# A change to a kernel

A Trainium2 kernel in raw Bass. Each change is traced through the code before it is run; then its result is given, and at the end why.

## The inputs

From the reference program:

~~~python
kernel_name = 'mk_flamingo_gated_d2_seqx_r4_6a0ac6'
~~~

The reference program's inputs, by name, type and shape:

~~~text
x: float32 [8, 512, 256]
ctx_1024: float32 [8, 512, 256]
mask_Bx1xS2_if1: int32 [8, 1, 512]
g_xattn: float32 [2]
g_ffn: float32 [2]
L0_xattn_wq: float32 [256, 256]
L0_xattn_bq: float32 [256]
L0_xattn_wk: float32 [256, 256]
L0_xattn_bk: float32 [256]
L0_xattn_wv: float32 [256, 256]
L0_xattn_bv: float32 [256]
L0_xattn_wo: float32 [256, 256]
L0_xattn_bo: float32 [256]
L0_ffn_wg: float32 [256, 8]
L0_ffn_fc1_w: float32 [8, 1024, 256]
L0_ffn_fc1_b: float32 [8, 1024]
L0_ffn_fc2_w: float32 [8, 1024, 256]
L0_ffn_fc2_b: float32 [8, 256]
L0_ffn_ln_gamma: float32 [256]
L0_ffn_ln_beta: float32 [256]
L1_xattn_q_map: float32 [256, 256]
L1_xattn_k_map: float32 [256, 256]
L1_xattn_v_map: float32 [256, 256]
L1_xattn_output_map: float32 [256, 256]
L1_ffn_weight: float32 [256, 256]
L1_ffn_bias: float32 [256]
~~~

## The kernel

This version passes the check below. Parts that the changes do not touch are left out, as marked.

~~~python
from contextlib import ExitStack
import concourse.bass as bass
from concourse import mybir
F32 = mybir.dt.float32
BF16 = mybir.dt.bfloat16
F32R = mybir.dt.float32r
I32 = mybir.dt.int32
ACT = mybir.ActivationFunctionType
ALU = mybir.AluOpType
AX = mybir.AxisListType
ds = bass.ds
P = 128
B, SEQ, D = 8, 512, 256
TPB = SEQ // P
NT = B * TPB
N = B * SEQ
KD = D // P
H, DH = 16, 16
G, HG = 4, 4
E, FF = 8, 1024
# ... lines 21 to 26 left out
TILES = CHUNK // P
# ... lines 28 to 68 left out
        self.sem, self.k = sem, 0
# ... lines 70 to 72 left out
def build(nc, a, out, stop=99):
    ctx = ExitStack()
    with ctx:
        S = Shared()
        S.nc, S.a, S.out, S.w = nc, a, out, {}
        S.sem = lambda name: ctx.enter_context(nc.semaphore(name))
        S.stage_sems, S.sems_ctx = [], ExitStack()
        def sb(name, shape, dt=F32):
            return ctx.enter_context(nc.sbuf_tensor(name, shape, dt))
# ... lines 82 to 84 left out
        S.X = sb("X", [P, NT, D])
        S.BIG = sb("BIG", [P, NT, D])
        S.ident = sb("ident", [P, P])
        S.identb = sb("identb", [P, P], BF16)
        S.onesb = sb("onesb", [P, P], BF16)
        S.triu = sb("triu", [P, P], BF16)
        S.rank8 = sb("rank8", [P, E])
        S.half = sb("half", [P, TPB])
        S.tg = sb("tg", [P, 4])
        S.w0 = sb("w0", [P, 4, KD, D])
# ... lines 95 to 98 left out
        S.w["wg"] = sb("wg", [P, KD, E])
# ... lines 100 to 103 left out
        S.b1T = sb("b1T", [P, E * KF])
        S.idx = sb("idx", [P, 2, NT])
        S.gate = sb("gate", [P, 2, NT])
        S.logit = sb("logit", [P, NT, E])
        S.slot_get = sb("slot_get", [P, SLOTS], I32)
        S.slot_put = sb("slot_put", [P, SLOTS], I32)
        S.amax = sb("amax", [P, B])
        S.wscale, S.wrscale = sb("wscale", [P, 1]), sb("wrscale", [P, 1])
        S.wquant = sb("wquant", [P, KD, D], BF16)
        S.qs = [dram(f"qs{l}", (H, 2, DH, N)) for l in range(2)]
        S.ks = [dram(f"ks{l}", (H, 2, DH, N)) for l in range(2)]
        S.key_centre = [dram(f"key_centre{l}", (8, N)) for l in range(2)]
        S.query_centre = dram("query_centre", (8, SEQ))
        S.outs = [dram(f"outs{l}", (B * G, HG, 32, SEQ)) for l in range(2)]
        S.normed = dram("normed", (N, D))
        S.ytok = dram("ytok", (E * CAP + 2 * N, D))
# ... lines 120 to 135 left out
    for sem in S.stage_sems:
        e.sem_clear(sem)
    S.stage_sems = []
# ... lines 139 to 152 left out
class Norm:
    def __init__(self, S, sb, sem, n="", sets=2):
        self.S, self.sets = S, sets
# ... lines 156 to 161 left out
    def stats(self, e, b, j, src):
        if past(b * TPB):
            e.wait_ge(self.agg, b * TPB)
        for t in range(TPB):
            e.bn_stats(self.stats6[:, t, :], src[:, t, :]).then_inc(self.stated, 1)
        if past((b + 1) * TPB):
            e.wait_ge(self.stated, (b + 1) * TPB)
        for t in range(TPB):
            e.bn_aggr(self.mv[j][:, t, :], self.stats6[:, t, :]).then_inc(self.agg, 1)
# ... lines 171 to 187 left out
        self.shifted = sem("shifted")
# ... lines 189 to 195 left out
    def activate(self, e, b, src, dst):
        j = b % 2
        e.wait_ge(self.shifted, 2 * b + 2)
        for t in range(TPB):
            e.activation(dst[:, t, :], src[:, t, :], ACT.Identity, bias=self.shift[j][:, t:t + 1],
                         scale=self.rstd[j][:, t:t + 1]).then_inc(self.normed, 1)
    def wait(self, e, b):
        if past((b + 1) * TPB):
            e.wait_ge(self.normed, (b + 1) * TPB)
# ... lines 205 to 216 left out
        self.S, self.l, self.ctx = S, l, ExitStack()
        sb = lambda name, shape, dt=F32: self.ctx.enter_context(S.nc.sbuf_tensor(f"i{l}_{name}", shape, dt))
# ... lines 219 to 225 left out
        self.room = sb("room", [P, 8, KD * SEQ])
        self.blank = S.sem(f"i{l}_blank")
        self.ld = [S.sem(f"i{l}_ld{j}") for j in range(EARLY_GROUPS)]
# ... lines 229 to 275 left out
class Ahead:
    def __init__(self, inputs, banks, sem):
        self.inputs, self.banks = inputs, banks
        self.made, self.taken, self.parted, self.turned, self.moved = (
            sem(f"ahead_{x}") for x in ("made", "taken", "parted", "turned", "moved"))
# ... lines 281 to 290 left out
    def turn(self, e):
        halves, whole = max_halves(self.inputs.nparts[0]), max_whole(self.inputs.nmax[0])
        e.wait_ge(self.taken, UNITS)
        e.tensor_copy(halves[:, :, 0, :], whole).then_inc(self.parted, 1)
        e.wait_ge(self.parted, 1)
        e.tensor_tensor(halves[:, :, 1, :], whole, halves[:, :, 0, :], ALU.subtract).then_inc(self.parted, 1)
        e.wait_ge(self.parted, 2)
        e.transpose(self.inputs.nT[0][:, :], self.inputs.nparts[0][:, :].bitcast(F32)).then_inc(self.turned, 1)
# ... lines 299 to 316 left out
        out, src = moves[m]
# ... lines 318 to 326 left out
class Projection:
    def __init__(self, sem, name, dst, full, parts, stored, steps=1):
        self.name, self.dst, self.full, self.parts, self.stored, self.steps = name, dst, full, parts, stored, steps
        self.depth = len(parts)
        self.done, self.taken, self.high, self.low = (sem(f"{x}_{name}") for x in ("done", "taken", "high", "low"))
    def cut_high(self, e, b, evictions):
        e.wait_ge(self.taken, (b + 1) * evictions)
        if b >= self.depth:
            e.wait_ge(self.stored[b % self.depth], 64 * (b // self.depth))
        e.activation(self.parts[b % self.depth][HI], self.full[:, :, :], ACT.Copy).then_inc(self.high, 1)
    def cut_low(self, e, b):
        hi, lo = self.parts[b % self.depth]
        e.wait_ge(self.high, b + 1)
        e.tensor_tensor(lo, self.full[:, :, :], hi, ALU.subtract).then_inc(self.low, 1)
# ... lines 341 to 354 left out
def project_values(e, out, w, src, which=range(TPB)):
# ... lines 356 to 367 left out
def project(S):
    nc, a = S.nc, S.a
    S.values = values = Values(S, 0)
    S.inputs = inputs = Inputs(S, 0)
    ctx, sb, ps, sem = scope(S, "p")
    with ctx:
        cT = [sb(f"cT{p}", [P, KD, SEQ], F32R) for p in ("hi", "lo")]
        hn = S.BIG[:, 2 * TPB:3 * TPB, :]
        hT = [sb(f"hT{p}", [P, KD, SEQ], F32R) for p in ("hi", "lo")]
# ... lines 377 to 384 left out
        nb = Norm(S, sb, sem)
        nb.use_shift(sb, sem)
# ... lines 387 to 389 left out
        pC, pH = ps("pC", [P, KD, SEQ]), ps("pH", [P, KD, SEQ])
        pJ = [ps(f"pJ{j}", [P, KD, SEQ]) for j in range(2)]
        ahead = Ahead(inputs, (pC, pH), sem)
        one, counted = sem("one"), sem("counted")
        S.ld_c, S.ld_x = [sem(f"first_c{j}") for j in range(2)], [sem(f"ld_x{j}") for j in range(3)]
        S.ld_m, S.ld_small = [sem(f"ld_m{j}") for j in range(2)], sem("ld_small")
# ... lines 396 to 399 left out
        ld, st = sem("ld"), sem("st")
# ... lines 401 to 420 left out
        with nc.Block() as block:
            @block.sync
            def _(e):
# ... lines 424 to 450 left out
                for b in range(B):
# ... lines 452 to 463 left out
                    if b == 1:
                        for w, src in (("wq1", "L1_xattn_q_map"), ("wk1", "L1_xattn_k_map"),
                                       ("wv1", "L1_xattn_v_map"), ("wo1", "L1_xattn_output_map"), ("wg", "L0_ffn_wg")):
                            e.dma_start(S.w[w][:, :, :], a[src].rearrange("(k p) o -> p k o", p=P)).then_inc(ld, 16)
                        for w, src in (("gamma_b", "L0_ffn_ln_gamma"), ("beta_b", "L0_ffn_ln_beta"), ("fb_b", "L1_ffn_bias")):
                            e.dma_start(S.w[w][:, :], a[src].rearrange("(o n) -> o n", o=1).broadcast_to([P, D])).then_inc(ld, 16)
# ... lines 470 to 473 left out
                e.wait_ge(ld, 16 * 8)
            @block.tensor
            def _(e):
                def turn_context(b):
                    if b > B - ROUNDS_AHEAD:
                        e.wait_ge(ahead.taken, 2 * (b - B + ROUNDS_AHEAD) - 1)
# ... lines 480 to 485 left out
                    turn(e, S, pC, context_buffer(S, b)).then_inc(turned_c, 1)
                def turn_tokens(b):
                    nb.wait(e, b)
                    if b:
                        e.wait_ge(low_h, b)
                    if b > B - ROUNDS_AHEAD:
                        e.wait_ge(ahead.taken, 2 * (b - B + ROUNDS_AHEAD))
                    turn(e, S, pH, hn).then_inc(turned_h, 1)
# ... lines 494 to 506 left out
                for b in range(B):
# ... lines 508 to 530 left out
                    e.wait_ge(k0.taken, (b + 1) * KD)
                    project_heads(e, q0_bank(b), w["q0"], hT).then_inc(q0.done, 1)
# ... lines 533 to 537 left out
                e.transpose(pb, b1raw[:, :], S.ident[0:E * KF, 0:E * KF]).then_inc(tr, 1)
# ... lines 539 to 569 left out
            def _(e):
                load_weight(e, 2, "L0_xattn_wv", ld_raw["v0"])
                load_weight(e, 0, "L0_xattn_wq", ld_raw["q0"])
                def high_weight(n, j):
                    e.wait_ge(tr, n + 1)
                    if j == "v0":
                        e.activation(w[j][HI], columns(pw[j]), ACT.Copy).then_inc(whi, 1)
                    else:
                        e.activation(dims_first(w[j][HI], True), dims_first(columns(pw[j]), False), ACT.Copy,
                                     scale=0.25 if j == "q0" else 1.0).then_inc(whi, 1)
                def high_context(b):
# ... lines 581 to 583 left out
                    e.activation(cT[HI][:, :, :], pC[:, :, :], ACT.Copy).then_inc(high_c, 1)
                def high_tokens(b):
# ... lines 586 to 588 left out
                    e.activation(hT[HI][:, :, :], pH[:, :, :], ACT.Copy).then_inc(high_h, 1)
                def normalise(b):
                    if b:
                        e.wait_ge(turned_h, b)
                    nb.activate(e, b, S.X[:, tiles(b), :], hn)
# ... lines 594 to 605 left out
                e.activation(bq4[:, :], S.w["bq"][:, :], ACT.Copy, scale=0.25).then_inc(one, 1)
                e.wait_ge(one, 1)
                normalise(0)
                for b in range(B):
# ... lines 610 to 614 left out
                    e.activation(values.of(b), by_head(as_tokens(v0_bank(b))), ACT.Copy).then_inc(v_taken, 1)
# ... lines 616 to 620 left out
                e.activation(S.tg[:, :], gl[:, :], ACT.Tanh).then_inc(ev, 1)
                e.wait_ge(tr, 5)
                e.activation(S.w["wo0"], columns(pw["o0"]), ACT.Copy).then_inc(ev, 1)
                e.activation(S.b1T[:, :], pb, ACT.Copy).then_inc(ev, 1)
# ... lines 625 to 627 left out
            def _(e):
                def mask(b):
                    e.wait_ge(S.ld_m[b % 2], 16 * (b // 2 + 1))
                    if b:
                        e.wait_ge(k0.taken, b * KD)
                    e.tensor_scalar(mb[:, :], mask_buffer(S, b), 0.0, None, ALU.not_equal).then_inc(mke, 1)
                def stats(b):
                    e.wait_ge(S.ld_x[b if b < 2 else b // 4 * 2], 16 if b < 2 else 32)
                    if b >= 2:
                        e.wait_ge(nb.shifted, 2 * b - 2)
                        nb.wait(e, b - 2)
                    nb.stats(e, b, b % 2, S.X[:, tiles(b), :])
                def low_queries(b):
                    hi, lo = q0.parts[b % 2]
                    for t in range(KD):
                        e.wait_ge(q0.high, b * KD + t + 1)
                        e.scalar_tensor_tensor(out=lo[:, t, :], in0=q0_bank(b)[:, t, :], scalar=bq4[:, t:t + 1], in1=hi[:, t, :],
                                               op0=ALU.add, op1=ALU.subtract).then_inc(q0.low, 1)
# ... lines 646 to 648 left out
                def low_tokens(b):
                    e.wait_ge(high_h, b + 1)
                    e.tensor_tensor(hT[LO][:, :, :], pH[:, :, :], hT[HI][:, :, :], ALU.subtract).then_inc(low_h, 1)
# ... lines 652 to 668 left out
                e.tensor_scalar(mf[:, 0, :], mi, 0.0, -1.0, ALU.not_equal, ALU.add).then_inc(c.up(), 1)
# ... lines 670 to 683 left out
                for b in range(B):
# ... lines 685 to 691 left out
                    for t in range(KD):
                        e.scalar_tensor_tensor(out=k0.full[:, t, :], in0=k0_bank(b)[:, t, :], scalar=S.w["bk"][:, t:t + 1],
                                               in1=mb[:, :], op0=ALU.add, op1=ALU.mult).then_inc(k0.taken, 1)
# ... lines 695 to 709 left out
                ahead.turn(e)
# ... lines 711 to 714 left out
                e.tensor_tensor(S.w["bo_b"][:, :], S.w["bo_b"][:, :], pv, ALU.add).then_inc(widened, 1)
def out_rows(S, b, g):
    r, kd = (g % 2) * HALF, g // 2
    return S.BIG[r:r + HALF, b * TPB + kd * KD:b * TPB + (kd + 1) * KD, :].rearrange("p t d -> p (t d)")
def attended(S, b, k, t):
    return S.BIG[:, b * TPB + k * KD:b * TPB + (k + 1) * KD, :].rearrange("p t d -> p (t d)")[:, t * P:(t + 1) * P]
EARLY_BATCHES = 6
SCALED_AHEAD = 3
EARLY, LATE = range(2)
class Division:
    ROWS = slice(0, EARLY_BATCHES * H), slice(EARLY_BATCHES * H, B * H)
    def __init__(self, S, l):
        self.S, self.ctx = S, ExitStack()
        sb = lambda name, shape, dt=F32: self.ctx.enter_context(S.nc.sbuf_tensor(f"d{l}_{name}", shape, dt))
# ... lines 729 to 737 left out
    def invert(self, e, part):
        batches = (EARLY_BATCHES, B - EARLY_BATCHES)[part]
        e.wait_ge(self.back[part], 2 * 16 * G * batches)
        e.reciprocal(self.rec[self.ROWS[part], :], self.den[self.ROWS[part], :]).then_inc(self.inverted, 1)
    def cut_high(self, e, part):
        e.wait_ge(self.inverted, part + 1)
        e.activation(self.parts[HI][self.ROWS[part], :], self.rec[self.ROWS[part], :], ACT.Copy).then_inc(self.high, 1)
# ... lines 745 to 747 left out
    def cut_low(self, e, part):
        rows = self.ROWS[part]
        e.wait_ge(self.high, part + 1)
        e.tensor_tensor(self.parts[LO][rows, :], self.rec[rows, :], self.parts[HI][rows, :], ALU.subtract).then_inc(self.low, 1)
    def scale(self, e, src, b, k):
        rows = self.S.BIG[:, b * TPB + k * KD:b * TPB + (k + 1) * KD, :].rearrange("p t d -> p (t d)")
        e.wait_ge(self.spread, b * KD + k + 1)
        e.tensor_tensor(rows, rows, src[:, :], ALU.mult).then_inc(self.scaled, 1)
# ... lines 756 to 767 left out
def attention(S, l):
    nc = S.nc
    S.division = division = Division(S, l)
    ctx, sb, ps, sem = scope(S, f"a{l}")
# ... lines 772 to 774 left out
    with ctx:
        inputs = S.inputs
# ... lines 777 to 779 left out
        pexp = [inputs.room[:, 2 * t:2 * t + 2, :].rearrange("p a (k t) -> p (a k) t", k=KD) for t in range(TPB)]
        nmax, nparts, nT = inputs.nmax, inputs.nparts, inputs.nT
        osb = [sb(f"osb{j}", [P, SEQ]) for j in range(2)]
        ring = ps("ring", [P, BANKS, SEQ])
        pout = ps("pout", [P, SEQ])
# ... lines 785 to 790 left out
        ld_first = inputs.ld + [sem(f"ld_first{j}") for j in range(EARLY_GROUPS, G)]
        ld = [sem(f"ld{j}", keep=True) for j in range(G)]
        mrow = [sem(f"mrow{j}") for j in range(G)]
        maxed, reduced, cut, nturned = (sem(x) for x in ("maxed", "reduced", "cut", "nturned"))
        scored, exped, summed, taken = (sem(x) for x in ("scored", "exped", "summed", "taken"))
# ... lines 796 to 807 left out
        def loaded(e, n):
            if n < G:
                e.wait_ge(ld_first[n], 16 * LOADS)
            else:
                e.wait_ge(ld[n % G], 16 * LOADS * (n // G))
        with nc.Block() as block:
            @block.sync
            def _(e):
# ... lines 816 to 821 left out
                def store_outputs(n):
                    e.wait_ge(taken, n + 1)
                    e.dma_start(S.outs[l][n, :, :, :], osb[n % 2][:, :]).then_inc(oput[n % 2], 16)
                def load_outputs(n):
                    back = division.back[EARLY if n // G < EARLY_BATCHES else LATE]
                    e.wait_ge(oput[n % 2], 16 * (n // 2 + 1))
                    e.dma_start(out_rows(S, n // G, n % G), S.outs[l][n, :, 0:DH, :]).then_inc(back, 16)
                    e.dma_start(division.den[n * HG:(n + 1) * HG, :], S.outs[l][n, :, DH, :]).then_inc(back, 16)
# ... lines 830 to 848 left out
            def _(e):
                def load(n):
                    e.wait_ge(scored, (n - G + 1) * U)
                    load_group(S, l, e, n, q[n % G], k[n % G], ld[n % G], range(LOADS))
# ... lines 853 to 855 left out
                division.make_pick(e)
                if l == 0:
                    e.tensor_scalar(S.w["bo_b"][:, :], S.w["bo_b"][:, :], S.tg[:, 0:1], None, ALU.mult).then_inc(biased, 1)
                    e.wait_ge(biased, 1)
                inputs.wait_stored(e)
                for n in range(NG):
                    if n + G < NG:
                        load(n + G)
                    if l == 0 and n % G == 1:
                        x = S.X[:, tiles(n // G), :]
                        e.tensor_tensor(x, x, over_tiles(S.w["bo_b"]), ALU.add).then_inc(added, 1)
# ... lines 867 to 870 left out
            def _(e):
# ... lines 872 to 885 left out
                def values(n, t, half):
                    b, g = n // G, n % G
                    if t == 0 and half == 0 and n:
                        e.wait_ge(taken, n)
# ... lines 890 to 897 left out
                for n in range(NG):
                    for i in range(U):
# ... lines 900 to 905 left out
                        elif s == PAIRED:
                            e.wait_ge(exped, 2 * s - 3)
                        elif s == PAIRED + 1:
# ... lines 909 to 919 left out
                        elif n and i < VALUE_LAG - 1:
# ... lines 921 to 924 left out
                for b in range(SCALED_AHEAD):
                    for kd in range(KD):
                        division.spread_rows(e, spread_bank(b, kd), b, kd)
            @block.scalar
            def _(e):
                def take_outputs(n):
# ... lines 931 to 933 left out
                    e.activation(osb[n % 2][:, :], pout[:, :], ACT.Copy).then_inc(taken, 1)
# ... lines 935 to 947 left out
            def _(e):
# ... lines 949 to 968 left out
                def quantise_weight():
# ... lines 970 to 986 left out
                    e.wait_ge(c.sem, c.k)
                    e.tensor_tensor(wa[:, :, :], wv[:, :, :], wm[:, :, :], ALU.add).then_inc(c.up(), 1)
                    e.wait_ge(c.sem, c.k)
                    e.tensor_tensor(S.wquant[:, :, :], wa[:, :, :], wm[:, :, :], ALU.subtract).then_inc(c.up(), 1)
                e.memset(pout[:, :], 0.0).then_inc(clear, 1)
                for m in range(AHEAD, NG * U):
                    reduce(m)
                    if m % U == U - 1:
                        turn_maxima(m // U)
                if l == 1:
                    quantise_weight()
                division.invert(e, EARLY)
                division.copy_high(e, EARLY)
                division.cut_low(e, EARLY)
                for b in range(SCALED_AHEAD):
                    for kd in range(KD):
                        division.scale(e, spread_bank(b, kd), b, kd)
def tiles(b):
    return ds(b * TPB, TPB)
def turn(e, S, out, src):
    for k in range(KD):
        for t in range(TPB):
            last = e.transpose(out[:, k, t * P:(t + 1) * P], src[:, t, k * P:(k + 1) * P], S.ident[:, :])
    return last
def apply_weight(e, out, srcT, w):
    for t in range(TPB):
        for k in range(KD):
            last = e.matmul(out[:, t, :], srcT[:, k, t * P:(t + 1) * P], w[:, k, :], start=(k == 0), stop=(k == KD - 1))
    return last
def over_tiles(v, n=TPB):
    return v[:, :].rearrange("p (o d) -> p o d", o=1).broadcast_to([P, n, D])
def output_product(e, S, out, b, w):
    for t in range(TPB):
        for k in range(KD):
            last = e.matmul(out[:, t, :], attended(S, b, k, t), w[:, k, :], start=(k == 0), stop=(k == KD - 1))
    return last
def route(S):
# ... lines 1024 to 1039 stand in the diff
                def spread(b, k):
                    e.wait_ge(division.scaled, b * KD + k)
                    division.spread_rows(e, pD, b, k)
                def output(b):
                    e.wait_ge(division.scaled, (b + 1) * KD)
                    if b >= 2:
                        e.wait_ge(upd, b - 1)
# ... lines 1047 to 1060 stand in the diff
                output(2)
                spread(SCALED_AHEAD, 1)
                for b in range(B):
                    if b + SCALED_AHEAD + 1 < B:
                        spread(b + SCALED_AHEAD + 1, 0)
                    turn_normed(b)
                    if b + SCALED_AHEAD < B:
# ... lines 1068 to 1088 stand in the diff
                for b in range(B):
                    e.dma_start(S.ytok[E * CAP + b * ZROWS * P:E * CAP + (b + 1) * ZROWS * P, :].rearrange("(p r) d -> p r d", p=P),
                                zeros[:, :, :]).then_inc(cleared, 16)
                for b in range(B):
                    nb.wait(e, b)
                    e.dma_start(S.normed[b * SEQ:(b + 1) * SEQ, :].rearrange("(t p) d -> p t d", p=P),
                                S.BIG[:, tiles(b), :]).then_inc(kept, 16)
                e.wait_ge(cleared, 16 * B)
                e.wait_ge(kept, 16 * B)
            @block.gpsimd
            def _(e):
                e.memset(zeros[:, :, :], 0.0).then_inc(zeroed, 1)
                for b in range(B):
# ... lines 1102 to 1129 stand in the diff
def place(S):
    nc = S.nc
    ctx, sb, ps, sem = scope(S, "l")
    QUARTERS, QT = 4, NT // 2
    sem = lambda name, keep=True: S.sem(f"l_{name}")
    S.fc = ExpertWeights(S)
    with ctx:
        S.onehot = sb("onehot", [P, 2 * E, NT], BF16)
        tot = sb("tot", [P, 2 * E, NT])
        scan = [S.w[w][:, :, :].rearrange("p k (x t) -> p (k x) t", t=NT) for w in ("wq0", "wk0")]
        loc = sb("loc", [P, 2 * E, NT])
        mine = sb("mine", [P, 2 * E, NT])
        sel, keep, at, t2, t3, c0, c1, place_of, key = (sb(x, [P, 2, NT]) for x in (
            "sel", "keep", "at", "t2", "t3", "c0", "c1", "place_of", "key"))
        count, countb, partition = sb("count", [P, P]), sb("countb", [P, P], BF16), sb("partition", [P, 1])
        unused, other = sb("unused", [P, SLOTS]), sb("other", [P, 3 * NT])
        held, lost, second, spare, token = (sb(x, [P, SLOTS]) for x in ("held", "lost", "second", "spare", "token"))
        c0_hot = [sb(f"c0_hot{j}", [P, QT, P], BF16) for j in range(2)]
        key_hot = [sb(f"key_hot{j}", [P, QT, 2, SLOTS], BF16) for j in range(2)]
        S.fc.first_raw(sb("raw_first", [P, KF, D]))
        lmax, lsum, rsum, gs, gc, gr = (sb(x, [P, NT]) for x in ("lmax", "lsum", "rsum", "gs", "gc", "gr"))
        less, ex, score, is_top, rank = (sb(x, [P, NT, E]) for x in ("less", "ex", "score", "is_top", "rank"))
        top, topr = sb("top", [P, 2, NT]), sb("topr", [P, 2, NT])
        pC, pT = ps("pC", [P, 2 * E, NT]), ps("pT", [P, 2 * E, NT])
        pS = ps("pS", [P, 2, SLOTS])
        mm, ramps, vc, exd, chosen, scaled, marked, built, slotted = (sem(x) for x in (
            "mm", "ramps", "vc", "exd", "chosen", "scaled", "marked", "built", "slotted"))
        with nc.Block() as block:
            @block.tensor
            def _(e):
                e.wait_ge(chosen, 1)
                flat = S.onehot[:, :, :].rearrange("p e t -> p (e t)")
                e.matmul(pC[:, :, :].rearrange("p e t -> p (e t)"), S.triu[:, :], flat, start=True, stop=True).then_inc(mm, 1)
                e.matmul(pT[:, :, :].rearrange("p e t -> p (e t)"), S.onesb[:, :], flat, start=True, stop=True).then_inc(mm, 1)
                for qq in range(QUARTERS):
                    S.fc.turn_fc1(e, 0, 0, qq)
                    e.wait_ge(built, qq + 1)
                    for m in range(QT):
# ... lines 1168 to 1184 left out
            def _(e):
                c = Chain(vc)
                each_expert = lambda v: v.rearrange("p (t o) -> p t o", o=1).broadcast_to([P, NT, E])
                e.tensor_reduce(lmax[:, :], S.logit[:, :, :], AX.X, ALU.max).then_inc(c.up(), 1)
                e.wait_ge(c.sem, c.k)
                e.tensor_tensor(less[:, :, :], S.logit[:, :, :], each_expert(lmax[:, :]), ALU.subtract).then_inc(c.up(), 1)
                e.wait_ge(exd, 1)
                e.tensor_reduce(lsum[:, :], ex[:, :, :], AX.X, ALU.add).then_inc(c.up(), 1)
# ... lines 1193 to 1197 left out
                for kk in range(2):
                    e.tensor_reduce(top[:, kk, :], score[:, :, :], AX.X, ALU.max).then_inc(c.up(), 1)
# ... lines 1200 to 1202 left out
                    ranks = S.rank8[:, :].rearrange("p (o x) -> p o x", o=1).broadcast_to([P, NT, E])
                    e.tensor_tensor(rank[:, :, :], is_top[:, :, :], ranks, ALU.mult).then_inc(c.up(), 1)
                    e.wait_ge(c.sem, c.k)
                    e.tensor_reduce(topr[:, kk, :], rank[:, :, :], AX.X, ALU.max).then_inc(c.up(), 1)
# ... lines 1207 to 1209 left out
                    ins = e.tensor_copy(S.onehot[:, kk * E:(kk + 1) * E, :].rearrange("p x t -> p t x"), is_top[:, :, :])
                    if kk == 0:
                        ins.then_inc(c.up(), 1)
                        e.scalar_tensor_tensor(out=score[:, :, :], in0=is_top[:, :, :], scalar=-2.0, in1=score[:, :, :],
                                                     op0=ALU.mult, op1=ALU.add).then_inc(c.up(), 1)
# ... lines 1215 to 1217 left out
                e.tensor_scalar(S.idx[:, :, :], topr[:, :, :], -1.0, float(E), ALU.mult, ALU.add).then_inc(c.up(), 1)
                e.tensor_tensor(gs[:, :], top[:, 0, :], top[:, 1, :], ALU.add).then_inc(c.up(), 1)
# ... lines 1220 to 1224 left out
                e.tensor_tensor(S.gate[:, :, :], top[:, :, :],
                                      gr[:, :].rearrange("p (o t) -> p o t", o=1).broadcast_to([P, 2, NT]), ALU.mult).then_inc(c.up(), 1)
# ... lines 1227 to 1231 left out
                for n, d in enumerate((1, 2, 4, 8, 16)):
                    dst = scan[n % 2]
                    e.tensor_tensor(dst[:, :, d:NT], src[:, :, d:NT], src[:, :, 0:NT - d], ALU.add).then_inc(c.up(), 1)
# ... lines 1235 to 1239 left out
                e.tensor_tensor(mine[:, :, :], loc[:, :, :], pC[:, :, :], ALU.add).then_inc(c.up(), 1)
                e.wait_ge(c.sem, c.k)
                e.tensor_tensor(mine[:, E:2 * E, :], mine[:, E:2 * E, :],
                                      src[:, 0:E, NT - 1:NT].broadcast_to([P, E, NT]), ALU.add).then_inc(c.up(), 1)
# ... lines 1244 to 1246 left out
                for kk in range(2):
                    e.tensor_reduce(sel[:, kk, :], loc[:, kk * E:(kk + 1) * E, :].rearrange("p x t -> p t x"), AX.X, ALU.add).then_inc(c.up(), 1)
                e.wait_ge(c.sem, c.k)
                e.tensor_scalar(at[:, :, :], sel[:, :, :], -1.0, None, ALU.add).then_inc(c.up(), 1)
                e.wait_ge(c.sem, c.k)
                e.tensor_scalar(t2[:, :, :], at[:, :, :], 1.0 / P, -(P - 1) / (2.0 * P), ALU.mult, ALU.add).then_inc(c.up(), 1)
                e.tensor_scalar(keep[:, :, :], at[:, :, :], float(CAP), None, ALU.is_lt).then_inc(c.up(), 1)
                e.wait_ge(c.sem, c.k)
                e.tensor_scalar(t3[:, :, :], t2[:, :, :], 1.5 * 2.0 ** 23, None, ALU.add).then_inc(c.up(), 1)
                e.wait_ge(c.sem, c.k)
                e.tensor_scalar(c1[:, :, :], t3[:, :, :], -1.5 * 2.0 ** 23, None, ALU.add).then_inc(c.up(), 1)
                e.wait_ge(c.sem, c.k)
                e.scalar_tensor_tensor(out=c0[:, :, :], in0=c1[:, :, :], scalar=-float(P), in1=at[:, :, :],
                                       op0=ALU.mult, op1=ALU.add).then_inc(c.up(), 1)
                e.scalar_tensor_tensor(out=place_of[:, :, :], in0=S.idx[:, :, :], scalar=float(CAP // P), in1=c1[:, :, :],
                                       op0=ALU.mult, op1=ALU.add).then_inc(c.up(), 1)
                e.wait_ge(c.sem, c.k)
                e.scalar_tensor_tensor(out=key[:, :, :], in0=place_of[:, :, :], scalar=1.0, in1=keep[:, :, :],
                                       op0=ALU.add, op1=ALU.mult).then_inc(c.up(), 1)
                e.wait_ge(ramps, 5)
                e.wait_ge(c.sem, c.k)
                for qq in range(QUARTERS):
# ... lines 1269 to 1271 left out
                    for m in range(QT):
                        t = qq % 2 * QT + m
                        e.tensor_scalar(c0_hot[j][:, m, :], countb[:, :], c0[:, kk, t:t + 1], None, ALU.is_equal).then_inc(marked, 1)
                        e.tensor_scalar(key_hot[j][:, m, 0, :], countb[:, 1:SLOTS + 1], key[:, kk, t:t + 1],
                                        float(kk * NT + t + 1), ALU.is_equal, ALU.mult).then_inc(marked, 1)
# ... lines 1277 to 1284 left out
                e.scalar_tensor_tensor(out=token[:, :], in0=held[:, :], scalar=float(P), in1=pS[:, 1, :],
                                       op0=ALU.mult, op1=ALU.add).then_inc(c.up(), 1)
                e.scalar_tensor_tensor(out=lost[:, :], in0=held[:, :], scalar=0.0, in1=other[:, 0:SLOTS],
                                       op0=ALU.is_equal, op1=ALU.mult).then_inc(c.up(), 1)
                e.tensor_scalar(second[:, :], held[:, :], float(NT), -float(N), ALU.is_gt, ALU.mult).then_inc(c.up(), 1)
# ... lines 1290 to 1292 left out
                e.tensor_tensor(lost[:, :], lost[:, :], second[:, :], ALU.add).then_inc(c.up(), 1)
                e.scalar_tensor_tensor(out=S.slot_put[:, :], in0=token[:, :], scalar=float(E * CAP - P), in1=spare[:, :],
                                       op0=ALU.add, op1=ALU.add).then_inc(c.up(), 1)
                e.wait_ge(c.sem, c.k)
                e.scalar_tensor_tensor(out=S.slot_get[:, :], in0=token[:, :], scalar=-float(P), in1=lost[:, :],
                                       op0=ALU.add, op1=ALU.add).then_inc(c.up(), 1)
            @block.gpsimd
            def _(e):
# ... lines 1301 to 1304 left out
                e.iota(unused[:, :], pattern=[[P, SLOTS]], base=P - E * CAP, channel_multiplier=1,
                       allow_small_or_imprecise_dtypes=True).then_inc(ramps, 1)
                e.iota(other[:, :], pattern=[[0, 3], [P, NT]], base=P, channel_multiplier=1,
# ... lines 1308 to 1311 left out
                for w in ("gamma_b", "beta_b"):
                    e.tensor_scalar(S.w[w][:, :], S.w[w][:, :], S.tg[:, 2:3], None, ALU.mult).then_inc(scaled, 1)
# ... lines 1314 to 1316 left out
    S.sems_ctx = ExitStack()
class ExpertWeights:
    GROUPS = 4
    def __init__(self, S):
        self.S, self.ctx = S, ExitStack()
        sb = lambda name, shape, dt=F32: self.ctx.enter_context(S.nc.sbuf_tensor(f"fc_{name}", shape, dt))
# ... lines 1323 to 1326 left out
        self.turned = self.ctx.enter_context(S.nc.psum_tensor("fc_turned", [P, 4, P], F32))
# ... lines 1328 to 1343 left out
    def turn_fc1(self, e, n, x, w):
# ... lines 1345 to 1350 left out
        for j in range(4):
            last = e.transpose(self.turned[:, j, :], self.raw_fc1(n)[:, j0 + j, k * P:(k + 1) * P], self.S.ident[:, :])
        last.then_inc(self.trw, 1)
    def take_fc1(self, e, n, x, w):
# ... lines 1355 to 1357 left out
        cut(e, self.w1T[x][HI][:, k, j0 * P:(j0 + 4) * P], self.w1T[x][LO][:, k, j0 * P:(j0 + 4) * P],
            self.turned[:, :, :], self.wte, 2 * m)
    def take_fc1_high(self, e, n, x, w):
# ... lines 1361 to 1364 left out
        e.activation(self.w1T[x][HI][:, k, j0 * P:(j0 + 4) * P], self.turned[:, :, :], ACT.Copy).then_inc(self.wte, 1)
    def take_fc1_low(self, e, n, x, w):
        m, k, j0 = n * self.GROUPS + w, w // 2, (w % 2) * 4
        e.wait_ge(self.wte, 2 * m + 1)
        e.tensor_tensor(self.w1T[x][LO][:, k, j0 * P:(j0 + 4) * P], self.turned[:, :, :],
                        self.w1T[x][HI][:, k, j0 * P:(j0 + 4) * P], ALU.subtract).then_inc(self.wte, 1)
    def cut_fc2_high(self, e, n, x, w):
# ... lines 1372 to 1376 left out
        e.activation(self.w2[x][:, at, HI, :], self.raw[:, at, :], ACT.Copy).then_inc(self.w2e, 1)
# ... lines 1378 to 1395 left out
def experts(S):
    nc, a = S.nc, S.a
    ctx, sb, ps, sem = scope(S, "e")
    with ctx:
# ... lines 1400 to 1406 left out
        pH = [ps(f"pH{j}", [P, SEQ]) for j in range(2)]
        pY = [ps(f"pY{t}", [P, 2, D]) for t in range(TILES)]
        ldb = sem("ldb")
        S.first_context = sem("first_context")
        ldr = [sem(f"ldr{j}", keep=True) for j in range(2)]
        shifted = sem("shifted")
        trr, rte, up, act, hi, lo, used, down, summed, ye = (sem(x) for x in (
            "trr", "rte", "up", "act", "hi", "lo", "used", "down", "summed", "ye"))
        S.yst = yst = sem("yst", keep=True)
        fc, WG = S.fc, S.fc.GROUPS
        w1T, w2, turned = fc.w1T, fc.w2, fc.turned
        CHUNKS, STEPS = E * NCH, E * NCH * KF
# ... lines 1419 to 1422 left out
        with nc.Block() as block:
            @block.sync
            def _(e):
                e.dma_start(b2[:, :], a["L0_ffn_fc2_b"][0:1, :].broadcast_to([P, D])).then_inc(ldb, 16)
                for n in range(1, E):
                    fc.load_fc2(e, n)
                    if n + 1 < E:
# ... lines 1430 to 1436 left out
            def _(e):
                def turn_rows(m, g):
# ... lines 1439 to 1443 left out
                    for k in range(KD):
                        for t in range(t0, t1):
                            last = e.transpose(turned[:, 2 * k + t - t0, :], rows[:, t, k * P:(k + 1) * P], S.ident[:, :])
# ... lines 1447 to 1505 left out
            def _(e):
                for s in range(STEPS):
# ... lines 1508 to 1522 left out
                    e.activation(hid[s % 3][HI][:, :], full[s % 2][:, :], ACT.Copy).then_inc(hi, 1)
            @block.vector
            def _(e):
# ... lines 1526 to 1531 left out
                def take_output(m):
                    def first(t):
                        e.wait_ge(down, m * TILES + t + 1)
                        e.tensor_tensor(y[:, t, :], pY[t][:, LO, :], b2[:, :], ALU.add).then_inc(summed, 1)
# ... lines 1536 to 1539 left out
                    for t in range(TILES):
# ... lines 1541 to 1543 left out
                        e.tensor_tensor(y[:, t, :], pY[t][:, HI, :], y[:, t, :], ALU.add).then_inc(ye, 1)
# ... lines 1545 to 1565 left out
            def _(e):
# ... lines 1567 to 1575 left out
                for m in range(CHUNKS):
                    if m < B:
                        x = S.X[:, tiles(m), :]
                        e.tensor_tensor(x, x, over_tiles(S.w["beta_b"]), ALU.add).then_inc(shifted, 1)
# ... lines 1580 to 1596 left out
def combine(S):
    nc = S.nc
    S.values = values = Values(S, 1)
    S.inputs = inputs = Inputs(S, 1)
    ctx, sb, ps, sem = scope(S, "c")
    with ctx:
# ... lines 1603 to 1606 left out
        hT = sb("hT", [P, KD, SEQ])
        nb1, nb2 = Norm(S, sb, sem, "1", 1), Norm(S, sb, sem, "2", 2)
        product, shift = ([sb(f"{x}{j}", [P, TPB]) for j in range(2)] for x in ("product", "shift"))
        shifted = sem("shifted")
# ... lines 1611 to 1613 left out
        pH, pQ = ps("pH", [P, KD, SEQ]), ps("pQ", [P, KD, SEQ])
        pC, pK = ps("pC", [P, KD, SEQ]), ps("pK", [P, KD, SEQ])
        ahead = Ahead(inputs, (pC, pK), sem)
        wq1, wk1, ordered = S.w["wv0"], S.w["wo0"], sem("ordered")
# ... lines 1618 to 1623 left out
        added, centred, upd, trh, hte = (sem(x) for x in ("added", "centred", "upd", "trh", "hte"))
        ADDS = 2 * TPB
        with nc.Block() as block:
            @block.gpsimd
            def _(e):
# ... lines 1629 to 1639 left out
                e.wait_ge(S.yst, 16 * E * NCH * TILES)
# ... lines 1641 to 1645 left out
                for i in range(B):
# ... lines 1647 to 1654 left out
                    e.tensor_tensor(product[i % 2][:, :], nb2.mv[i % 2][:, :, 0], nb2.rstd[i % 2][:, :], ALU.mult).then_inc(shifted, 1)
                    e.wait_ge(shifted, 2 * i + 1)
                    e.tensor_scalar(shift[i % 2][:, :], product[i % 2][:, :], -1.0, None, ALU.mult).then_inc(shifted, 1)
# ... lines 1658 to 1660 left out
            def _(e):
# ... lines 1662 to 1668 left out
                for b in range(B):
                    x, acc = S.X[:, tiles(b), :], S.BIG[:, tiles(b), :]
                    for kk in range(2):
                        e.wait_ge(got[b % 2][kk], 16 * (b // 2 + 1))
                        for t in range(TPB):
                            e.scalar_tensor_tensor(out=acc[:, t, :], in0=yg[b % 2][:, kk, t, :],
                                                   scalar=S.gate[:, kk, ds(b * TPB + t, 1)], in1=acc[:, t, :],
                                                   op0=ALU.mult, op1=ALU.add).then_inc(added, 1)
# ... lines 1677 to 1684 left out
                    for t in range(TPB):
                        e.scalar_tensor_tensor(out=x[:, t, :], in0=acc[:, t, :], scalar=nb1.rstd[0][:, t:t + 1], in1=x[:, t, :],
                                               op0=ALU.mult, op1=ALU.add).then_inc(upd, 1)
                    e.wait_ge(upd, (b + 1) * TPB)
# ... lines 1689 to 1702 left out
            def _(e):
                def turn_context(b):
# ... lines 1705 to 1707 left out
                    turn(e, S, pC, context).then_inc(turned_c, 1)
# ... lines 1709 to 1713 left out
                def values_of(b):
                    e.wait_ge(k1.taken, b + 1)
                    apply_weight(e, as_tokens(pK), cT[b % 2], S.w["wv1"]).then_inc(v_done, 1)
                def turn_normed(b):
                    nb2.wait(e, b)
                    if b:
                        e.wait_ge(hte, b)
                    turn(e, S, pH, hn).then_inc(trh, 1)
                def queries(b):
                    e.wait_ge(hte, b + 1)
# ... lines 1724 to 1757 left out
            def _(e):
                def take_context(b):
# ... lines 1760 to 1762 left out
                    e.activation(cT[b % 2][:, :, :], pC[:, :, :], ACT.Copy).then_inc(taken_c, 1)
                def take_keys(b):
# ... lines 1765 to 1767 left out
                    e.activation(k1.full[:, :, :], pK[:, :, :], ACT.Copy).then_inc(k1.taken, 1)
# ... lines 1769 to 1772 left out
                def normalise(b):
                    e.wait_ge(shifted, 2 * b + 2)
                    if b:
                        e.wait_ge(trh, b)
                    for t in range(TPB):
                        e.activation(hn[:, t, :], S.X[:, b * TPB + t, :], ACT.Identity, bias=shift[b % 2][:, t:t + 1],
                                     scale=nb2.rstd[b % 2][:, t:t + 1]).then_inc(nb2.normed, 1)
                def take_turned(b):
                    e.wait_ge(trh, b + 1)
                    if b:
                        e.wait_ge(q_done, b)
                    e.activation(hT[:, :, :], pH[:, :, :], ACT.Copy).then_inc(hte, 1)
# ... lines 1785 to 1834 left out
def merge(S):
    nc, division = S.nc, S.division
    ctx, sb, ps, sem = scope(S, "m")
    with ctx:
        nb = Norm(S, sb, sem)
        nb.use_shift(sb, sem)
        pY = [ps(f"pY{j}", [P, TPB, D]) for j in range(2)]
        pD = [ps(f"pD{j}", [P, SEQ]) for j in range(KD)]
        pW = ps("pW", [P, KD, D], BF16)
        yd, upd, maxed, wtr, wte = (sem(x) for x in ("yd", "upd", "maxed", "wtr", "wte"))
        with nc.Block() as block:
# ... lines 1846 to 1880 left out
            def _(e):
                def scale(b):
                    for k in range(KD):
                        division.scale(e, pD[k], b, k)
# ... lines 1885 to 1913 left out
def quantise(S):
    nc = S.nc
    ctx, sb, ps, sem = scope(S, "q")
    with ctx:
        am, scale, rscale, inv1, inv, floor = (sb(x, [P, 1]) for x in ("am", "scale", "rscale", "inv1", "inv", "floor"))
# ... lines 1919 to 1931 left out
        pY = [ps(f"pY{j}", [P, TPB, D]) for j in range(2)]
        turned, factored, oned = sem("turned"), sem("factored"), sem("oned")
        MOST, FACTOR, SCALE, LIFTED = 1, 5, 6, 17
        scaled, masked, made, added, rounded = (sem(x) for x in ("scaled", "masked", "made", "added", "rounded"))
        trv, vte, yd, fin = (sem(x) for x in ("trv", "vte", "yd", "fin"))
        st = [sem(f"st{j}") for j in range(2)]
        with nc.Block() as block:
# ... lines 1939 to 1952 left out
            def _(e):
# ... lines 1954 to 1960 left out
                def take_turned(b):
                    e.wait_ge(trv, b + 1)
                    if b >= 2:
                        e.wait_ge(yd, b - 1)
                    e.activation(vqT[b % 2][:, :, :], pV[:, :, :], ACT.Copy).then_inc(vte, 1)
# ... lines 1966 to 2091 left out
~~~

## The check

Each version is built for the chip and then run in the instruction-level simulator with its race detector on. The run must end, and the outputs must be finite and agree with the reference within bounds. A version can fail by a data race, a semaphore race, a deadlock, NaN or inf, wrong values, a read of memory that it has not written, or a refusal by the build. The simulator fills memory that was never written with NaN and refuses most reads of bytes that still belong to an earlier tile.

## Change 1, to the kernel above

~~~diff
--- before.py
+++ after.py
@@ -1024,16 +1024,25 @@
     nc, division = S.nc, S.division
     ctx, sb, ps, sem = scope(S, "r")
     with ctx:
-        hT = sb("hT", [P, KD, SEQ])
+        hT = [S.inputs.room[:, j, :].rearrange("p (k t) -> p k t", k=KD) for j in range(2)]
         nb = Norm(S, sb, sem)
         nb.use_shift(sb, sem)
         pH = ps("pH", [P, KD, SEQ])
         pY = [ps(f"pY{j}", [P, TPB, D]) for j in range(2)]
-        pL = ps("pL", [P, TPB, E])
+        pL = ps("pL", [P, NT, E])
         pD = ps("pD", [P, SEQ])
         zeros, zeroed, cleared = sb("zeros", [P, ZROWS, D]), sem("zeroed"), sem("cleared")
         kept = sem("kept")
-        yd, upd, trh, hte, ld, lkept = (sem(x) for x in ("yd", "upd", "trh", "hte", "ld", "lkept"))
+        yd, upd, trh, hte, hte_late, ld, lkept = (sem(x) for x in ("yd", "upd", "trh", "hte", "hte_late", "ld", "lkept"))
+        LAST_OUTPUT, ON_VECTOR = B - SCALED_AHEAD - 1, B - 2
+        def turned(b):
+            late = b - LAST_OUTPUT - 2
+            return pH if late < 0 else pY[late % 2][:, :, :].rearrange("p t d -> p (t d)").rearrange("p (k q) -> p k q", k=KD)
+        def take_turned(b, e, copy, taken):
+            e.wait_ge(trh, b + 1)
+            if b >= 2:
+                e.wait_ge(ld, b - 1)
+            copy(hT[b % 2], turned(b)[:, :, :]).then_inc(taken, 1)
         with nc.Block() as block:
             @block.tensor
             def _(e):
@@ -1047,14 +1056,18 @@
                     output_product(e, S, pY[b % 2], b, S.w["wo0"]).then_inc(yd, 1)
                 def turn_normed(b):
                     nb.wait(e, b)
-                    if b:
-                        e.wait_ge(hte, b)
-                    turn(e, S, pH, S.BIG[:, tiles(b), :]).then_inc(trh, 1)
+                    if b <= LAST_OUTPUT + 1:
+                        if b:
+                            e.wait_ge(hte, b)
+                    else:
+                        e.wait_ge(upd, B)
+                    turn(e, S, turned(b), S.BIG[:, tiles(b), :]).then_inc(trh, 1)
                 def logits(b):
-                    e.wait_ge(hte, b + 1)
-                    if b:
-                        e.wait_ge(lkept, b)
-                    apply_weight(e, pL, hT, S.w["wg"]).then_inc(ld, 1)
+                    if b < ON_VECTOR:
+                        e.wait_ge(hte, b + 1)
+                    else:
+                        e.wait_ge(hte_late, b - ON_VECTOR + 1)
+                    apply_weight(e, pL[:, tiles(b), :], hT[b % 2], S.w["wg"]).then_inc(ld, 1)
                 output(0)
                 output(1)
                 spread(SCALED_AHEAD, 0)
@@ -1068,21 +1081,25 @@
                         output(b + SCALED_AHEAD)
                     if b + SCALED_AHEAD + 1 < B:
                         spread(b + SCALED_AHEAD + 1, 1)
-                    logits(b)
+                    if b <= LAST_OUTPUT:
+                        logits(b)
+                    elif b > LAST_OUTPUT + 1:
+                        logits(b - 1)
+                logits(B - 1)
             @block.scalar
             def _(e):
-                def take_turned(b):
-                    e.wait_ge(trh, b + 1)
-                    if b:
-                        e.wait_ge(ld, b)
-                    e.activation(hT[:, :, :], pH[:, :, :], ACT.Copy).then_inc(hte, 1)
-                for b in range(-1, B):
-                    if b >= 0:
-                        take_turned(b)
-                    if b + 1 < B:
-                        nb.activate(e, b + 1, S.X[:, tiles(b + 1), :], S.BIG[:, tiles(b + 1), :])
-                    if b == -1:
-                        division.cut_high(e, LATE)
+                def copy(out, src):
+                    return e.activation(out, src, ACT.Copy)
+                def normalise(b):
+                    nb.activate(e, b, S.X[:, tiles(b), :], S.BIG[:, tiles(b), :])
+                normalise(0)
+                division.cut_high(e, LATE)
+                for b in range(ON_VECTOR - 1):
+                    take_turned(b, e, copy, hte)
+                    normalise(b + 1)
+                normalise(ON_VECTOR)
+                take_turned(ON_VECTOR - 1, e, copy, hte)
+                normalise(B - 1)
             @block.sync
             def _(e):
                 e.wait_ge(zeroed, 1)
@@ -1102,28 +1119,28 @@
                     nb.power_and_shift(e, b)
             @block.vector
             def _(e):
-                for i in range(B + 2):
-                    if i < B:
-                        x = S.X[:, tiles(i), :]
-                        e.wait_ge(yd, i + 1)
-                        e.scalar_tensor_tensor(out=x, in0=pY[i % 2][:, :, :], scalar=S.tg[:, 0:1], in1=x,
-                                               op0=ALU.mult, op1=ALU.add).then_inc(upd, 1)
-                        if i and i + SCALED_AHEAD - 1 < B:
-                            division.scale(e, pD, i + SCALED_AHEAD - 1, 1)
-                        e.wait_ge(upd, i + 1)
-                        if i >= 2:
-                            e.wait_ge(nb.shifted, 2 * i - 2)
-                            nb.wait(e, i - 2)
-                        nb.stats(e, i, i % 2, x)
-                        if i == 0:
-                            division.invert(e, LATE)
-                        if i == 1:
-                            division.cut_low(e, LATE)
-                        if i + SCALED_AHEAD < B:
-                            division.scale(e, pD, i + SCALED_AHEAD, 0)
+                for i in range(B):
+                    x = S.X[:, tiles(i), :]
+                    e.wait_ge(yd, i + 1)
+                    e.scalar_tensor_tensor(out=x, in0=pY[i % 2][:, :, :], scalar=S.tg[:, 0:1], in1=x,
+                                           op0=ALU.mult, op1=ALU.add).then_inc(upd, 1)
+                    if i and i + SCALED_AHEAD - 1 < B:
+                        division.scale(e, pD, i + SCALED_AHEAD - 1, 1)
+                    e.wait_ge(upd, i + 1)
                     if i >= 2:
-                        e.wait_ge(ld, i - 1)
-                        e.tensor_copy(S.logit[:, tiles(i - 2), :], pL[:, :, :]).then_inc(lkept, 1)
+                        e.wait_ge(nb.shifted, 2 * i - 2)
+                        nb.wait(e, i - 2)
+                    nb.stats(e, i, i % 2, x)
+                    if i == 0:
+                        division.invert(e, LATE)
+                    if i == 1:
+                        division.cut_low(e, LATE)
+                    if i + SCALED_AHEAD < B:
+                        division.scale(e, pD, i + SCALED_AHEAD, 0)
+                for b in range(ON_VECTOR, B):
+                    take_turned(b, e, e.tensor_copy, hte_late)
+                e.wait_ge(ld, B)
+                e.tensor_copy(S.logit[:, :, :], pL[:, :, :]).then_inc(lkept, 1)
     S.division.ctx.close()
     S.inputs.ctx.close()
     S.values.ctx.close()
~~~

### Trace

1. The diff, hunk by hunk.
- `hT` changes from one [P, 2, 512] tensor to two views of `S.inputs.room`, slots 0 and 1.
- `pL` grows from [P, 4, 8] to [P, 32, 8].
- Semaphore `hte_late` is added, with `LAST_OUTPUT` = 8-3-1 = 4 and `ON_VECTOR` = 6.
- `turned(b)` selects `pH` or a view of `pY`. `take_turned` becomes shared.
- Tensor: `turn_normed` waits `hte >= b` for b <= 5 and `upd >= 8` for b = 6, 7. `logits(b)` writes `pL[:, tiles(b), :]` and drops its `lkept` wait. Logits 5 and 6 come one trip later, and logits 7 follows the loop.
- Scalar: copies 0 to 5, and normalise 6 moves before copy 5.
- Vector: the loop ends at B, logit copies leave it, copies 6 and 7 move here, and one final logit copy is added.

2. Operand shapes. `room` is `[P, 8, KD * SEQ]` F32. `room[:, j, :]` has 1024 elements, and `(k t)` with k=2 gives [P, 2, 512], the shape of the old `hT`. A late `turned(b)` flattens [P, 4, 256] to 1024 elements and splits it as [P, 2, 512]. Each half is 2048 bytes, one bank, so `out[:, k, t * P:(t + 1) * P]` stays inside a bank. `apply_weight` slices `out[:, t, :]` of a [P, 4, 8] view and `srcT[:, k, ...]` of an AP. All are F32 as before. The shapes close.

3. PSUM space. `pH` takes 2 banks, `pY` 4, `pD` 1, and `pL` takes 32*8*4 = 1024 bytes in one bank. That is 8 of 8, and `pL` stays within one bank as its 128-byte predecessor did. SBUF shrinks by the 4 KiB of the old `hT`. Space closes.

4. Is `room` alive and idle? `S.inputs.ctx.close()` comes after the route block, so it is alive. Its printed user is `pexp` in `attention`, a separate earlier block. The printed route instructions on gpsimd and sync touch `zeros`, norm data, BIG and DRAM, never `room`. The DMAs finishing the attention phase target `out_rows` (BIG) and `division.den`. The stage boundary code is partly left out, but the last `pexp` readers are matmuls feeding `pout`, which `taken`, the output stores and `division.back` follow. Route's work on BIG depends on the result of that chain. First write of slot 0 is `take_turned(0)`, before `logits(0)` waits `hte >= 1`. No NaN is read.

5. Reuse of `hT[b % 2]`. `take_turned(b)` for b >= 2 waits `ld >= b - 1`, meaning logits 0 to b-2 have completed. Trip 2: `ld >= 1`, logits 0 read slot 0. Trip 5: `ld >= 4`, logits 3 read slot 1. Trip 6 on Vector: `ld >= 5`, logits 4 read slot 0, and logits 4 waited `hte >= 5`, so Scalar's write 4 is ordered too. Trip 7: `ld >= 6`, logits 5 waited `hte >= 6`. Both slots close across the engine change.

6. Counts of `hte` and `hte_late`. Scalar increments `hte` for b = 0..4 in `range(ON_VECTOR - 1)` and once for 5, total 6. The largest waits are `turn_normed(5)` at 5 and `logits(5)` at 6. Vector increments `hte_late` twice; `logits(6)` waits 1 and `logits(7)` waits 2. Each semaphore has a single incrementing engine, and a copy increments at its completion. No wait can be met by another engine's increment.

7. Reuse of `pH`. Turn b for 1..5 waits `hte >= b`, so copy b-1 has read it. Turn 6 writes `pY[0]` and turn 7 `pY[1]`, so copy 5 on Scalar may run while turn 6 writes; the banks differ. This cannot collide.

8. Reuse of `pY`. Does turn 6 overwrite a product not yet consumed? Outputs 6 and 7 use `pY[0]` and `pY[1]`, and they are issued in trips 3 and 4. Vector's update i reads `pY[i % 2]` and increments `upd`. `e.wait_ge(upd, B)` needs all eight, so both regions have been read. Vector then reads `pY[0]` in copy 6 after `trh >= 7`, while turn 7 may write `pY[1]`. Those are different pairs of banks. Copy 7 waits `trh >= 8`. Closed.

9. `pL` without `lkept`. Batch b occupies columns 32b..32b+31 of 256, disjoint for all eight, so nothing is overwritten. Each tile's `start=(k == 0)` clears written bits over the bank. The Trainium skill's PSUM page says that only bits are cleared, not data. Each group of two matmuls finishes before the next starts, as matmuls start and complete in program order, so no open partial sum loses its bit. Vector touches the bank only after `e.wait_ge(ld, B)`, when all eight logits are done. This removes the same-bank contention that `lkept` guarded.

10. Deadlock, early trips. Tensor issues output 0, 1, spread(3,0), output 2, spread(3,1), then trip 0: spread(4,0), turn 0, output 3, spread(4,1), logits 0. Spread(4,0) waits `scaled >= 8`, from scale(3,1) on Vector at i=1. Vector at i=1 needs `yd >= 2`, already issued. Spread(4,1) needs `scaled >= 9`, scale(4,0) at the end of i=1. No Scalar wait blocks `stats(1)`. Invert, `cut_high` and `cut_low` keep their order relative to these scales. It advances.

11. Deadlock, middle. Tensor trip 3: spread(7,0) needs `scaled >= 14` from scale(6,1) at Vector i=4, which needs `yd >= 5`, output 4 of trip 1. Spread(7,1) needs `scaled >= 15`, scale(7,0) after stats 4, which waits for normalise 2. Scalar reaches normalise 2 after copy 1, which needs turn 1 of trip 1. Trip 4's output 7 needs `scaled >= 16`, scale(7,1) at i=5, with `upd >= 6` also from i=5. Both arrive.

12. Deadlock, end. Scalar: copy 4, normalise 5, normalise 6, copy 5, normalise 7. Normalise 6 needs shift 6, hence stats 6, which waits for normalise 4 and `shifted >= 10`; both lie behind. Turn 5 needs `hte >= 5` and normalise 5. Copy 5 then has `trh >= 6` and `ld >= 4`. Update 7 and stats 7 do not need copy 5; stats 7 needs normalise 5. Trip 6: turn 6, then logits 5 after copy 5. Trip 7: turn 7 after normalise 7, then logits 6. Vector copy 6 needs `trh >= 7` and `ld >= 5`, available at trip 6. Copy 7 needs `trh >= 8` and `ld >= 6`, both issued before logits 6's wait. Logits 7 gets `hte_late >= 2`, and the final copy gets `ld >= 8`. There is no cycle.

13. Removed Vector waits. The old `ld` waits guarded only the logit copy. The X update is still followed by `upd >= i + 1`; reuse of `mv` is guarded by `nb.shifted`, that of `stats6` by `agg`, and rewriting `pD` by `scaled`. Moving normalise 6 ahead of copy 5 affects only BIG tiles 24..27; `output(6)` finished reading them before update 6 and stats 6. `nb.wait(e, b)` still guards turns and stores.

14. Legality and values. Vector reads a single PSUM tensor and writes F32 SBUF. The final copy is [P, 32, 8] into `S.logit` of the same shape. A plain F32 copy on Vector gives what Scalar's `ACT.Copy` gave. `lkept` has no waiter left, and none is needed.

15. Weighing. No fault was found. The riskiest new access is turn 6 and 7 writing into `pY`, closed by `e.wait_ge(upd, B)`. Next is the handover of `hT` from Scalar to Vector, closed by `e.wait_ge(ld, b - 1)`. The remaining doubt is the partly unseen stage boundary before `room` is reused. The forecast is a pass.

Verdict before the run: it passes the check (chance of passing: 91 in 100).

### Result

The version passed the check. It also gave the right result on a Trainium2 chip.

## Why change 1 passed

A near version failed with a semaphore race:

~~~text
SemaphoreRace: DVE (I-7661) increments semaphore 208:r_hte from 6 to 7 and is not ordered after PE (I-7326)'s wait for it >= 6, which can be met by Activation (I-7416) (incremented it to 6) and also by this update: on hardware the wait may pass after either.
~~~

From that version to this one:

~~~diff
--- before.py
+++ after.py
@@ -1034,14 +1034,14 @@
         zeros, zeroed, cleared = sb("zeros", [P, ZROWS, D]), sem("zeroed"), sem("cleared")
         kept = sem("kept")
-        yd, upd, trh, hte, ld, lkept = (sem(x) for x in ("yd", "upd", "trh", "hte", "ld", "lkept"))
+        yd, upd, trh, hte, hte_late, ld, lkept = (sem(x) for x in ("yd", "upd", "trh", "hte", "hte_late", "ld", "lkept"))
         LAST_OUTPUT, ON_VECTOR = B - SCALED_AHEAD - 1, B - 2
         def turned(b):
             late = b - LAST_OUTPUT - 2
             return pH if late < 0 else pY[late % 2][:, :, :].rearrange("p t d -> p (t d)").rearrange("p (k q) -> p k q", k=KD)
-        def take_turned(b, e, copy):
+        def take_turned(b, e, copy, taken):
             e.wait_ge(trh, b + 1)
             if b >= 2:
                 e.wait_ge(ld, b - 1)
-            copy(hT[b % 2], turned(b)[:, :, :]).then_inc(hte, 1)
+            copy(hT[b % 2], turned(b)[:, :, :]).then_inc(taken, 1)
         with nc.Block() as block:
             @block.tensor
@@ -1064,5 +1064,8 @@
                     turn(e, S, turned(b), S.BIG[:, tiles(b), :]).then_inc(trh, 1)
                 def logits(b):
-                    e.wait_ge(hte, b + 1)
+                    if b < ON_VECTOR:
+                        e.wait_ge(hte, b + 1)
+                    else:
+                        e.wait_ge(hte_late, b - ON_VECTOR + 1)
                     apply_weight(e, pL[:, tiles(b), :], hT[b % 2], S.w["wg"]).then_inc(ld, 1)
                 output(0)
@@ -1093,8 +1096,8 @@
                 division.cut_high(e, LATE)
                 for b in range(ON_VECTOR - 1):
-                    take_turned(b, e, copy)
+                    take_turned(b, e, copy, hte)
                     normalise(b + 1)
                 normalise(ON_VECTOR)
-                take_turned(ON_VECTOR - 1, e, copy)
+                take_turned(ON_VECTOR - 1, e, copy, hte)
                 normalise(B - 1)
             @block.sync
@@ -1136,5 +1139,5 @@
                         division.scale(e, pD, i + SCALED_AHEAD, 0)
                 for b in range(ON_VECTOR, B):
-                    take_turned(b, e, e.tensor_copy)
+                    take_turned(b, e, e.tensor_copy, hte_late)
                 e.wait_ge(ld, B)
                 e.tensor_copy(S.logit[:, :, :], pL[:, :, :]).then_inc(lkept, 1)
~~~

The place most exposed is the handover of `hT` copies from Scalar to Vector. Scalar makes copies 0 to 5 and Vector makes 6 and 7. Vector's copy 6 waits for `trh >= 7` and `ld >= 5`: turn 6 and logits 4. Neither needs Scalar's copy 5, and Tensor issues turn 6 before `logits(5)`.

In the near version both engines incremented `hte`. Copies 0 to 4 plus copy 6 could bring it to 6, so `logits(5)` could read `hT[1]` before copy 5 had finished. The message names this pair: PE's wait for `>= 6`, met by Activation's increment to 6 or by DVE's update, which the run recorded as 6 to 7. The wrong read itself was not run.

Here Vector calls `take_turned(b, e, e.tensor_copy, hte_late)`. `hte` then has only Scalar's six increments, and `logits(5)` needs all of them. `logits(6)` and `logits(7)` wait for `hte_late` at 1 and 2, which only Vector supplies. Here, with `>=` waits and increments of 1, the rule is that an increment which a wait did not count must be ordered after the wait or after the increments that the wait counted.

The other new reuse, turns 6 and 7 writing into `pY`, is held by `e.wait_ge(upd, B)`: all eight updates have read their products by then.

The trace in hindsight. The forecast was right. Step 6 decided it: six `hte` increments from Scalar, two `hte_late` increments from Vector, and "No wait can be met by another engine's increment". That is exactly what the near version lacked. Steps 5, 8 and 9 close the slot, `pY` and `pL` reuses, and their counts recount correctly. Step 15 ranked the `pY` write first and the handover second, but tied the handover to `e.wait_ge(ld, b - 1)`, which protects slot reuse; the separate semaphore protects the count. Step 4 rested partly on left-out stage-boundary and attention lines. The simulator pass settles that for the checker, and the chip run gave the right result. Step 14's claim that `lkept` has no waiter can be read from the printed lines of `route` and the diff: the only wait on it, in `logits`, is removed.

To carry over. When some trips of a producer move to another engine, check whether the new engine's increment can reach a waited count before the old engine's last one. If nothing orders the two, as here, order them with a wait or give each engine's increments their own semaphore.
